# A change to a kernel

A Trainium2 kernel in raw Bass. Each change is traced through the code before it is run; then its result is given, and at the end why.

## The inputs

From the reference program:

~~~python
kernel_name = 'mk_dlrm_tower_d1_rec_r8_59fab8'
~~~

The reference program's inputs, by name, type and shape:

~~~text
dense_ctx: float32 [512, 16]
ids: int32 [512, 39]
tbl_0: float32 [1250, 64]
tbl_1: float32 [12500, 64]
tbl_2: float32 [1250, 64]
tbl_3: float32 [1250, 64]
tbl_4: float32 [1000, 64]
tbl_5: float32 [1000, 64]
tbl_6: float32 [125000, 64]
tbl_7: float32 [12500, 64]
tbl_8: float32 [1250, 64]
tbl_9: float32 [125000, 64]
tbl_10: float32 [1250, 64]
tbl_11: float32 [1000, 64]
tbl_12: float32 [12500, 64]
tbl_13: float32 [1000, 64]
tbl_14: float32 [1000, 64]
tbl_15: float32 [12500, 64]
tbl_16: float32 [1000, 64]
tbl_17: float32 [125000, 64]
tbl_18: float32 [1250, 64]
tbl_19: float32 [1000, 64]
tbl_20: float32 [12500, 64]
tbl_21: float32 [1250, 64]
tbl_22: float32 [1000, 64]
tbl_23: float32 [1250, 64]
tbl_24: float32 [1000, 64]
tbl_25: float32 [1250, 64]
tbl_26: float32 [1000, 64]
tbl_27: float32 [1250, 64]
tbl_28: float32 [1000, 64]
tbl_29: float32 [12500, 64]
tbl_30: float32 [1250, 64]
tbl_31: float32 [1000, 64]
tbl_32: float32 [1250, 64]
tbl_33: float32 [12500, 64]
tbl_34: float32 [1250, 64]
tbl_35: float32 [1250, 64]
tbl_36: float32 [1000, 64]
tbl_37: float32 [1000, 64]
tbl_38: float32 [1000, 64]
W_top1: float32 [757, 512]
b_top1: float32 [512]
W_top2: float32 [512, 256]
b_top2: float32 [256]
W_top3: float32 [256, 1]
~~~

## The kernel

This version passes the check below.

~~~python
from contextlib import ExitStack
import numpy as np
import concourse.bass as bass
from concourse import mybir
P = 128
BATCH, NUM_FIELDS, DIM, DENSE = 512, 39, 64, 16
HIDDEN1, HIDDEN2 = 512, 256
TILES = BATCH // P
SPLIT = 3
SET = 32
BLOCKS = {0: 10, 1: 98, 2: 10, 3: 10, 4: 8, 5: 8, 6: 977, 7: 98, 8: 10, 9: 977, 10: 10, 11: 8, 12: 98,
          13: 8, 14: 8, 15: 98, 16: 8, 17: 977, 18: 10, 19: 8, 20: 98, 21: 10, 22: 8, 23: 10, 24: 8,
          25: 10, 26: 8, 27: 10, 28: 8, 29: 98, 30: 10, 31: 8, 32: 10, 33: 98, 34: 10, 35: 10, 36: 8,
          37: 8, 38: 8}
WIDE, NARROW = 10, 8
SMALL = [f for f in range(NUM_FIELDS) if BLOCKS[f] == WIDE] + [f for f in range(NUM_FIELDS) if BLOCKS[f] == NARROW]
LARGE = [f for f in range(NUM_FIELDS) if BLOCKS[f] > WIDE]
NS, NL = len(SMALL), len(LARGE)
GROUPS = [(0, 2, WIDE), (2, 4, WIDE), (6, 4, WIDE), (10, 4, WIDE),
          (14, 5, NARROW), (19, 4, NARROW), (23, 3, NARROW), (26, 3, NARROW)]
FIRST_BLOCK = [sum(n * b for _, n, b in GROUPS[:g]) for g in range(len(GROUPS) + 1)]
ALL_BLOCKS = FIRST_BLOCK[-1]
SET_START = [0, 10, 19, NS]
PLACE = {}
for _i, _f in enumerate(SMALL):
    _s = max(s for s in range(3) if SET_START[s] <= _i)
    PLACE[_f] = SET * _s + SPLIT * (_i - SET_START[_s])
for _i, _f in enumerate(LARGE):
    PLACE[_f] = SET * 3 + SPLIT * _i
CHUNK_PAIRS = [128, 128, 128, 128, 118, 111]
CHUNK_ROWS = CHUNK_PAIRS[:-1] + [CHUNK_PAIRS[-1] + DENSE + 1]
CHUNKS = len(CHUNK_PAIRS)
def chunks_of_pairs():
    small = {f: n for n, f in enumerate(SMALL)}
    late = [GROUPS[g][0] for g in (5, 6, 7)]
    both_small, one_large = [[], [], [], []], [[], [], [], []]
    for i in range(NUM_FIELDS):
        for j in range(i + 1, NUM_FIELDS):
            stage = sum(max(small.get(i, -1), small.get(j, -1)) >= n for n in late)
            (both_small if i in small and j in small else one_large)[stage].append((i, j))
    queue = both_small[0][:128] + one_large[0] + both_small[0][128:]
    for stage in range(1, 4):
        queue += both_small[stage] + one_large[stage]
    chunks = [queue[sum(CHUNK_PAIRS[:c]):sum(CHUNK_PAIRS[:c + 1])] for c in range(CHUNKS)]
    assert len(queue) == sum(CHUNK_PAIRS) == NUM_FIELDS * (NUM_FIELDS - 1) // 2
    return chunks
STEPS = [((0,), 0, 4), ((1, 2), 0, 2), ((3,), 0, 2), ((1, 2, 3), 2, 3), ((4,), 0, 3), ((5,), 0, 3),
         ((1, 2, 3, 4), 3, 4), ((5,), 3, 4)]
EARLY = 3
TURNS = [(0, 64, 0, 4), (96, 128, 0, 2), (64, 96, 0, 4), (96, 128, 2, 3), (64, 96, 0, 4), (64, 96, 0, 4),
         (96, 128, 3, 4)]
def build(nc, ids, tables, large, consts, selectors, quad_w, w1, w2, dense_t, out):
    fp32, bf16, i32 = mybir.dt.float32, mybir.dt.bfloat16, mybir.dt.int32
    ALU, ACT, AX = mybir.AluOpType, mybir.ActivationFunctionType, mybir.AxisListType
    with ExitStack() as ctx:
        def sb(name, shape, dt):
            return ctx.enter_context(nc.sbuf_tensor(name, shape, dt))
        def sem(name):
            return ctx.enter_context(nc.semaphore(name))
        n_ids = TILES * NS
        ids_sb = sb("ids_sb", [P, TILES * NL + 2 * n_ids], i32)
        gather_ids = ids_sb[:, 0:TILES * NL]
        block_ids = ids_sb[:, TILES * NL:TILES * NL + n_ids]
        flat_ids = ids_sb[:, TILES * NL + n_ids:]
        block_of = sb("block_of", [P, n_ids], i32)
        row_of = sb("row_of", [P, n_ids], i32)
        row_sq = sb("row_sq", [P, n_ids], i32)
        row_sq_digit = sb("row_sq_digit", [P, 2, n_ids], i32)
        digits = sb("digits", [P, 3, n_ids], bf16)
        query = sb("query", [3, NS * BATCH], bf16)
        quad_w_sb = sb("quad_w_sb", [3, P], bf16)
        consts_sb = sb("consts_sb", [P, 1 + WIDE + 4], fp32)
        one_minus_sq = consts_sb[:, 0:1]
        block_iota = consts_sb[:, 1:1 + WIDE]
        b2_sb = consts_sb[:, 1 + WIDE:3 + WIDE]
        w3_sb = consts_sb[:, 3 + WIDE:5 + WIDE]
        sel_sb = sb("sel_sb", [P, 2 * CHUNKS + 1, P], bf16)
        ident = sel_sb[:, 2 * CHUNKS, :]
        tables_sb = sb("tables_sb", [P, ALL_BLOCKS, DIM], fp32)
        gathered = sb("gathered", [P, TILES, NL, DIM], fp32)
        row_sums = sb("row_sums", [P, ALL_BLOCKS], fp32)
        row_rest = sb("row_rest", [P, ALL_BLOCKS], fp32)
        row_parts = sb("row_parts", [P, SPLIT * ALL_BLOCKS], bf16)
        large_sums = sb("large_sums", [P, TILES, NL], fp32)
        large_rest = sb("large_rest", [P, TILES, NL], fp32)
        onehot = sb("onehot", [P, NS, BATCH], bf16)
        mask = sb("mask", [P, TILES * ALL_BLOCKS], bf16)
        masked = sb("masked", [P, 2, 512], fp32)
        parts = sb("parts", [P, TILES, P], bf16)
        parts_t = sb("parts_t", [P, BATCH], bf16)
        left = sb("left", [P, 2, 512], fp32)
        z = sb("z", [P, CHUNKS, BATCH], fp32)
        w1_sb = sb("w1_sb", [P, CHUNKS, HIDDEN1], fp32)
        w2_sb = sb("w2_sb", [P, HIDDEN1 // P, HIDDEN2], fp32)
        h1 = sb("h1", [P, HIDDEN1 // P, BATCH], fp32)
        h2 = sb("h2", [P, HIDDEN2 // P, BATCH], fp32)
        warm = sb("warm", [P, 1], fp32)
        y = sb("y", [1, BATCH], fp32)
        h1_ps = ctx.enter_context(nc.psum_tensor("h1_ps", [P, HIDDEN1 // P, 512], fp32))
        pair_ps = ctx.enter_context(nc.psum_tensor("pair_ps", [P, 2, 512], fp32))
        look_ps = ctx.enter_context(nc.psum_tensor("look_ps", [P, 512], fp32))
        turn_ps = ctx.enter_context(nc.psum_tensor("turn_ps", [P, 512], fp32))
        turn_bf = [ps.bitcast(bf16) for ps in [turn_ps[:, :]] * (len(TURNS) - 1) + [pair_ps[:, 0, :]]]
        h2_ps = [look_ps, turn_ps]
        y_ps = pair_ps[0:1, 1, :]
        ids_loaded = sem("ids_loaded")
        consts_loaded = sem("consts_loaded")
        quad_w_loaded = sem("quad_w_loaded")
        sel_loaded = sem("sel_loaded")
        tables_loaded = [sem(f"tables_loaded_{g}") for g in range(len(GROUPS))]
        w1_loaded = [sem(f"w1_loaded_{n}") for n in range(3)]
        w2_loaded = sem("w2_loaded")
        dense_loaded = sem("dense_loaded")
        query_loaded = sem("query_loaded")
        rows_gathered = [sem(f"rows_gathered_{t}") for t in range(TILES)]
        out_stored = sem("out_stored")
        zeros_set = sem("zeros_set")
        dve_steps = sem("dve_steps")
        digits_ready = sem("digits_ready")
        quads_ready = sem("quads_ready")
        onehots_ready = sem("onehots_ready")
        row_parts_ready = sem("row_parts_ready")
        lookups_ready = sem("lookups_ready")
        lookups_masked = sem("lookups_masked")
        small_parts_ready = sem("small_parts_ready")
        large_parts_ready = sem("large_parts_ready")
        turned = sem("turned")
        parts_t_ready = sem("parts_t_ready")
        pairs_selected = sem("pairs_selected")
        left_copied = sem("left_copied")
        z_ready = sem("z_ready")
        layer1_done = sem("layer1_done")
        h1_ready_act = sem("h1_ready_act")
        h1_ready_dve = sem("h1_ready_dve")
        layer2_done = sem("layer2_done")
        h2_ready_act = sem("h2_ready_act")
        h2_ready_dve = sem("h2_ready_dve")
        layer3_done = sem("layer3_done")
        y_ready = sem("y_ready")
        block = ctx.enter_context(nc.Block())
        @block.sync
        def _(sp):
            sp.dma_start(ids_sb[:, :], ids).then_inc(ids_loaded, 16)
            def load_tables(g):
                if g >= 2:
                    sp.wait_ge(tables_loaded[g - 2], 16)
                part = slice(FIRST_BLOCK[g], FIRST_BLOCK[g + 1])
                sp.dma_start(tables_sb[:, part, :], tables[:, part, :]).then_inc(tables_loaded[g], 16)
            def load_w1(n, first, end):
                sp.dma_start(w1_sb[:, first:end, :], w1[:, first:end, :]).then_inc(w1_loaded[n], 16)
            load_tables(0)
            sp.wait_ge(digits_ready, 1)
            for k in range(3):
                sp.dma_start(query[k:k + 1, :].rearrange("k (p n) -> k p n", p=P), digits[:, k, :])\
                  .then_inc(query_loaded, 16)
            load_tables(1)
            load_tables(2)
            load_tables(3)
            sp.dma_start(sel_sb[:, :, :], selectors).then_inc(sel_loaded, 16)
            load_tables(4)
            load_w1(0, 0, 3)
            load_tables(5)
            load_tables(6)
            load_w1(1, 3, 5)
            load_tables(7)
            load_w1(2, 5, 6)
            sp.dma_start(z[CHUNK_PAIRS[-1]:CHUNK_ROWS[-1], CHUNKS - 1, :], dense_t).then_inc(dense_loaded, 16)
            sp.dma_start(w2_sb[:, :, :], w2).then_inc(w2_loaded, 16)
            sp.wait_ge(y_ready, 1)
            sp.dma_start(out.rearrange("b a -> a b"), y[:, :]).then_inc(out_stored, 16)
            sp.wait_ge(out_stored, 16)
        @block.gpsimd
        def _(pool):
            pool.memset(parts[:, :, :], 0.0).then_inc(zeros_set, 1)
            pool.memset(parts_t[:, :], 0.0).then_inc(zeros_set, 1)
            pool.wait_ge(ids_loaded, 16)
            for t in range(TILES):
                for n in range(NL):
                    k = t * NL + n
                    pool.indirect_dma_start(
                        out=gathered[:, t, n, :], out_offset=None, in_=large[n],
                        in_offset=bass.IndirectOffsetOnAxis(ap=gather_ids[:, k:k + 1], axis=0))\
                        .then_inc(rows_gathered[t], 16)
        @block.scalar
        def _(act):
            act.dma_start(consts_sb[:, :], consts).then_inc(consts_loaded, 16)
            act.dma_start(quad_w_sb[:, :], quad_w).then_inc(quad_w_loaded, 16)
            act.wait_ge(consts_loaded, 16)
            nc.scalar.activation(warm[:, :], one_minus_sq, ACT.Relu)
            for f in range(NS):
                act.wait_ge(quads_ready, f + 1)
                nc.scalar.activation(onehot[:, f, :], pair_ps[:, f % 2, :], ACT.Relu, bias=one_minus_sq)\
                  .then_inc(onehots_ready, 1)
            def copy_turn(n):
                c0, c1, t0, t1 = TURNS[n]
                act.wait_ge(turned, n + 1)
                if n == 0:
                    act.wait_ge(zeros_set, 2)
                nc.scalar.activation(parts_t[c0:c1, t0 * P:t1 * P], turn_bf[n][c0:c1, t0 * P:t1 * P],
                                     ACT.Copy)\
                  .then_inc(parts_t_ready, 1)
            def copy_left(n):
                chunks, t0, t1 = STEPS[n]
                width = len(chunks) * (t1 - t0) * P
                act.wait_ge(pairs_selected, n + 1)
                if n >= 2:
                    act.wait_ge(z_ready, n - 1)
                nc.scalar.activation(left[:, n % 2, 0:width], pair_ps[:, 0, 0:width], ACT.Copy)\
                  .then_inc(left_copied, 1)
            def relu1(n, t0, t1):
                act.wait_ge(layer1_done, n + 1)
                nc.scalar.activation(h1[:, 0:2, t0 * P:t1 * P], h1_ps[:, 0:2, t0 * P:t1 * P], ACT.Relu)\
                  .then_inc(h1_ready_act, 1)
            def relu2(n, t0, t1):
                act.wait_ge(layer2_done, 2 * n + 1)
                nc.scalar.activation(h2[:, 0, t0 * P:t1 * P], h2_ps[0][:, t0 * P:t1 * P], ACT.Relu,
                                     bias=b2_sb[:, 0:1]).then_inc(h2_ready_act, 1)
            copy_turn(0)
            copy_left(0)
            copy_turn(1)
            copy_left(1)
            copy_turn(2)
            copy_left(2)
            copy_turn(3)
            copy_left(3)
            copy_turn(4)
            copy_left(4)
            copy_turn(5)
            copy_left(5)
            copy_turn(6)
            relu1(0, 0, EARLY)
            copy_left(6)
            copy_left(7)
            relu2(0, 0, EARLY)
            relu1(1, EARLY, TILES)
            relu2(1, EARLY, TILES)
        @block.tensor
        def _(pe):
            def quads(g):
                first, count, _ = GROUPS[g]
                for f in range(first, first + count):
                    if f >= 2:
                        pe.wait_ge(onehots_ready, f - 1)
                    nc.tensor.matmul(pair_ps[:, f % 2, :], quad_w_sb[:, :], query[:, f * BATCH:(f + 1) * BATCH],
                                     start=True, stop=True).then_inc(quads_ready, 1)
            def lookups(g):
                first, count, blocks = GROUPS[g]
                n = SPLIT * blocks
                pe.wait_ge(row_parts_ready, g + 1)
                pe.wait_ge(onehots_ready, first + count)
                if g >= 1:
                    pe.wait_ge(lookups_masked, g)
                for t in range(TILES):
                    for f in range(count):
                        at = (t * count + f) * n
                        src = SPLIT * FIRST_BLOCK[g] + f * n
                        last = nc.tensor.matmul(look_ps[:, at:at + n], onehot[:, first + f, t * P:(t + 1) * P],
                                                row_parts[:, src:src + n], start=True, stop=True)
                last.then_inc(lookups_ready, 1)
            def turn(n):
                c0, c1, t0, t1 = TURNS[n]
                for t in range(t0, t1):
                    last = nc.tensor.transpose(turn_bf[n][c0:c1, t * P:(t + 1) * P], parts[:, t, c0:c1], ident)
                last.then_inc(turned, 1)
            def select(n):
                chunks, t0, t1 = STEPS[n]
                w = (t1 - t0) * P
                rows = 64 if n == 0 else P
                if n >= 1:
                    pe.wait_ge(z_ready, n)
                for side in range(2):
                    for i, c in enumerate(chunks):
                        last = nc.tensor.matmul(pair_ps[:, side, i * w:(i + 1) * w], sel_sb[0:rows, 2 * c + side, :],
                                                parts_t[0:rows, t0 * P:t1 * P], start=True, stop=True)
                last.then_inc(pairs_selected, 1)
            def layer1(n):
                chunks, t0, t1 = STEPS[n]
                pe.wait_ge(z_ready, n + 1)
                for c in chunks:
                    rows = CHUNK_ROWS[c]
                    for m in range(HIDDEN1 // P):
                        last = nc.tensor.matmul(h1_ps[:, m, t0 * P:t1 * P], w1_sb[0:rows, c, m * P:(m + 1) * P],
                                                z[0:rows, c, t0 * P:t1 * P], start=(n == 0), stop=(c == CHUNKS - 1),
                                                skip_group_check=True)
                if CHUNKS - 1 in chunks:
                    last.then_inc(layer1_done, 1)
            def layer2(n, t0, t1):
                pe.wait_ge(h1_ready_act, n + 1)
                for m in range(HIDDEN2 // P):
                    for k in range(HIDDEN1 // P):
                        if m == 0 and k == 2:
                            pe.wait_ge(h1_ready_dve, n + 1)
                        last = nc.tensor.matmul(h2_ps[m][:, t0 * P:t1 * P], w2_sb[:, k, m * P:(m + 1) * P],
                                                h1[:, k, t0 * P:t1 * P], start=(k == 0), stop=(k == HIDDEN1 // P - 1))
                    last.then_inc(layer2_done, 1)
            def layer3(n, t0, t1):
                for k in range(HIDDEN2 // P):
                    pe.wait_ge(h2_ready_act if k == 0 else h2_ready_dve, n + 1)
                    last = nc.tensor.matmul(y_ps[:, t0 * P:t1 * P], w3_sb[:, k:k + 1],
                                            h2[:, k, t0 * P:t1 * P], start=(k == 0), stop=(k == HIDDEN2 // P - 1))
                last.then_inc(layer3_done, 1)
            pe.wait_ge(quad_w_loaded, 16)
            pe.wait_ge(query_loaded, 3 * 16)
            quads(0)
            quads(1)
            for g in range(5):
                quads(g + 2)
                if g == 4:
                    quads(7)
                lookups(g)
            pe.wait_ge(sel_loaded, 16)
            pe.wait_ge(small_parts_ready, 5)
            turn(0)
            pe.wait_ge(onehots_ready, NS)
            pe.wait_ge(parts_t_ready, 1)
            select(0)
            pe.wait_ge(large_parts_ready, 2)
            turn(1)
            pe.wait_ge(parts_t_ready, 2)
            select(1)
            pe.wait_ge(w1_loaded[0], 16)
            layer1(0)
            lookups(5)
            pe.wait_ge(small_parts_ready, 6)
            turn(2)
            pe.wait_ge(parts_t_ready, 3)
            select(2)
            layer1(1)
            lookups(6)
            pe.wait_ge(large_parts_ready, 3)
            turn(3)
            pe.wait_ge(parts_t_ready, 4)
            select(3)
            pe.wait_ge(w1_loaded[1], 16)
            layer1(2)
            pe.wait_ge(small_parts_ready, 7)
            turn(4)
            pe.wait_ge(parts_t_ready, 5)
            select(4)
            layer1(3)
            lookups(7)
            pe.wait_ge(small_parts_ready, 8)
            turn(5)
            pe.wait_ge(parts_t_ready, 6)
            select(5)
            layer1(4)
            pe.wait_ge(w1_loaded[2], 16)
            pe.wait_ge(dense_loaded, 16)
            layer1(5)
            pe.wait_ge(large_parts_ready, 4)
            turn(6)
            pe.wait_ge(parts_t_ready, 7)
            select(6)
            pe.wait_ge(w2_loaded, 16)
            layer2(0, 0, EARLY)
            select(7)
            layer1(6)
            layer1(7)
            layer3(0, 0, EARLY)
            layer2(1, EARLY, TILES)
            layer3(1, EARLY, TILES)
        @block.vector
        def _(dve):
            chain = [0]
            def link(instruction):
                chain[0] += 1
                instruction.then_inc(dve_steps, 1)
                dve.wait_ge(dve_steps, chain[0])
            def split(total, rest, hi, mid, lo, done, between=(lambda: None, lambda: None)):
                nc.vector.tensor_copy(hi, total).then_inc(dve_steps, 1)
                chain[0] += 1
                after_hi = chain[0]
                between[0]()
                dve.wait_ge(dve_steps, after_hi)
                nc.vector.tensor_tensor(rest, total, hi, ALU.subtract).then_inc(dve_steps, 1)
                chain[0] += 1
                after_rest = chain[0]
                between[1]()
                dve.wait_ge(dve_steps, after_rest)
                link(nc.vector.tensor_copy(mid, rest))
                nc.vector.tensor_tensor(lo, rest, mid, ALU.subtract).then_inc(done, 1)
            def sum_rows(g):
                part = slice(FIRST_BLOCK[g], FIRST_BLOCK[g + 1])
                dve.wait_ge(tables_loaded[g], 16)
                link(nc.vector.tensor_reduce(row_sums[:, part], tables_sb[:, part, :], op=ALU.add, axis=AX.X))
            def split_rows(g, between=(lambda: None, lambda: None)):
                _, count, blocks = GROUPS[g]
                a, b = FIRST_BLOCK[g], FIRST_BLOCK[g + 1]
                by_part = row_parts[:, SPLIT * a:SPLIT * b].rearrange("p (f s c) -> p f s c", s=SPLIT, c=blocks)
                split(row_sums[:, a:b].rearrange("p (f c) -> p f c", c=blocks),
                      row_rest[:, a:b].rearrange("p (f c) -> p f c", c=blocks),
                      by_part[:, :, 0, :], by_part[:, :, 1, :], by_part[:, :, 2, :], row_parts_ready, between)
            def keep_block(g):
                _, count, blocks = GROUPS[g]
                n = TILES * count
                keep = mask[:, TILES * FIRST_BLOCK[g]:TILES * FIRST_BLOCK[g + 1]].rearrange("p (n c) -> p n c", c=blocks)
                dve.wait_ge(lookups_ready, g + 1)
                nc.vector.tensor_tensor(
                    masked[:, g % 2, 0:n * SPLIT * blocks].rearrange("p (n s c) -> p n s c", s=SPLIT, c=blocks),
                    look_ps[:, 0:n * SPLIT * blocks].rearrange("p (n s c) -> p n s c", s=SPLIT, c=blocks),
                    keep.unsqueeze(2).to_broadcast([P, n, SPLIT, blocks]), ALU.mult).then_inc(lookups_masked, 1)
            def sum_blocks(g):
                first, count, blocks = GROUPS[g]
                place = PLACE[SMALL[first]]
                dve.wait_ge(lookups_masked, g + 1)
                with nc.allow_low_precision(reason="a sum of one bfloat16 value and zeros is exact"):
                    nc.vector.tensor_reduce(
                        parts[:, :, place:place + SPLIT * count],
                        masked[:, g % 2, 0:TILES * count * SPLIT * blocks]
                        .rearrange("p (t m c) -> p t m c", t=TILES, c=blocks),
                        op=ALU.add, axis=AX.X).then_inc(small_parts_ready, 1)
            def large_parts(t):
                dve.wait_ge(rows_gathered[t], NL * 16)
                link(nc.vector.tensor_reduce(large_sums[:, t, :], gathered[:, t, :, :], op=ALU.add, axis=AX.X))
                by_part = parts[:, t, 3 * SET:3 * SET + SPLIT * NL].rearrange("p (f s) -> p f s", s=SPLIT)
                split(large_sums[:, t, :], large_rest[:, t, :], by_part[:, :, 0], by_part[:, :, 1], by_part[:, :, 2],
                      large_parts_ready)
            def multiply_pairs(n):
                chunks, t0, t1 = STEPS[n]
                w = (t1 - t0) * P
                rows = min(CHUNK_PAIRS[c] for c in chunks) if len(chunks) == 1 else P
                cols = slice(0, len(chunks) * w)
                dve.wait_ge(left_copied, n + 1)
                nc.vector.tensor_tensor(
                    z[0:rows, chunks[0]:chunks[0] + len(chunks), t0 * P:t1 * P],
                    pair_ps[0:rows, 1, cols].rearrange("p (c w) -> p c w", w=w),
                    left[0:rows, n % 2, cols].rearrange("p (c w) -> p c w", w=w), ALU.mult).then_inc(z_ready, 1)
            def relu1(n, t0, t1):
                dve.wait_ge(layer1_done, n + 1)
                nc.vector.tensor_scalar(h1[:, 2:4, t0 * P:t1 * P], h1_ps[:, 2:4, t0 * P:t1 * P], 0.0, None, ALU.max)\
                  .then_inc(h1_ready_dve, 1)
            def relu2(n, t0, t1):
                dve.wait_ge(layer2_done, 2 * n + 2)
                nc.vector.tensor_scalar(h2[:, 1, t0 * P:t1 * P], h2_ps[1][:, t0 * P:t1 * P], b2_sb[:, 1:2], 0.0,
                                        ALU.add, ALU.max).then_inc(h2_ready_dve, 1)
            dve.wait_ge(ids_loaded, 16)
            link(nc.vector.tensor_scalar(row_of[:, :], flat_ids, P - 1, None, ALU.bitwise_and))
            nc.vector.tensor_copy(digits[:, 2, :], row_of[:, :])
            link(nc.vector.tensor_tensor(row_sq[:, :], row_of[:, :], row_of[:, :], ALU.mult))
            nc.vector.tensor_scalar(row_sq_digit[:, 0, :], row_sq[:, :], 7, None, ALU.logical_shift_right)
            link(nc.vector.tensor_scalar(row_sq_digit[:, 1, :], row_sq[:, :], P - 1, None, ALU.bitwise_and))
            nc.vector.tensor_copy(digits[:, 0:2, :], row_sq_digit[:, :, :]).then_inc(digits_ready, 1)
            link(nc.vector.tensor_scalar(block_of[:, :], block_ids, 7, None, ALU.logical_shift_right))
            dve.wait_ge(consts_loaded, 16)
            n_wide = GROUPS[3][0] + GROUPS[3][1]
            for a, b, blocks in ((0, n_wide, WIDE), (n_wide, NS, NARROW)):
                n = TILES * (b - a)
                at = TILES * WIDE * a
                link(nc.vector.tensor_tensor(
                    mask[:, at:at + n * blocks].rearrange("p (n c) -> p n c", c=blocks),
                    block_of[:, TILES * a:TILES * b].unsqueeze(2).to_broadcast([P, n, blocks]),
                    block_iota[:, 0:blocks].unsqueeze(1).to_broadcast([P, n, blocks]), ALU.is_equal))
            dve.wait_ge(zeros_set, 2)
            sum_rows(0)
            split_rows(0)
            for g in range(1, 6):
                sum_rows(g)
                split_rows(g, (lambda: keep_block(g - 1), lambda: sum_blocks(g - 1)))
                if g == 4:
                    large_parts(0)
            large_parts(1)
            multiply_pairs(0)
            sum_rows(6)
            multiply_pairs(1)
            split_rows(6, (lambda: keep_block(5), lambda: sum_blocks(5)))
            multiply_pairs(2)
            sum_rows(7)
            split_rows(7, (lambda: keep_block(6), lambda: sum_blocks(6)))
            large_parts(2)
            multiply_pairs(3)
            keep_block(7)
            sum_blocks(7)
            multiply_pairs(4)
            multiply_pairs(5)
            large_parts(3)
            relu1(0, 0, EARLY)
            multiply_pairs(6)
            multiply_pairs(7)
            relu2(0, 0, EARLY)
            relu1(1, EARLY, TILES)
            relu2(1, EARLY, TILES)
            dve.wait_ge(layer3_done, 2)
            nc.vector.tensor_copy(y[:, :], y_ps).then_inc(y_ready, 1)
def kernel(**inputs):
    import ml_dtypes
    import concourse.bacc as bacc
    from concourse.bass_utils import run_bass_kernel_spmd
    a = {k: np.asarray(v) for k, v in inputs.items()}
    for f in range(NUM_FIELDS):
        assert -(-a[f"tbl_{f}"].shape[0] // P) == BLOCKS[f]
    ids = a["ids"]
    by_tile = ids.reshape(TILES, P, NUM_FIELDS).transpose(1, 0, 2)
    ids_all = np.concatenate(
        [by_tile[:, :, LARGE].reshape(P, -1)]
        + [by_tile[:, :, SMALL[s:s + n]].reshape(P, -1) for s, n, _ in GROUPS]
        + [np.ascontiguousarray(ids[:, SMALL].T).reshape(P, -1)], axis=1)
    def blocked(f):
        rows = a[f"tbl_{f}"]
        padded = np.zeros((BLOCKS[f] * P, DIM), rows.dtype)
        padded[:rows.shape[0]] = rows
        return padded.reshape(BLOCKS[f], P, DIM).transpose(1, 0, 2)
    tables = np.concatenate([blocked(f) for f in SMALL], axis=1)
    chunks = chunks_of_pairs()
    number = {}
    for i in range(NUM_FIELDS):
        for j in range(i + 1, NUM_FIELDS):
            number[i, j] = len(number)
    w1 = np.zeros((P, CHUNKS, HIDDEN1), np.float32)
    selectors = np.zeros((P, 2 * CHUNKS + 1, P), ml_dtypes.bfloat16)
    for c, pairs in enumerate(chunks):
        w1[:len(pairs), c] = a["W_top1"][[number[p] for p in pairs]]
        for r, pair in enumerate(pairs):
            for side in range(2):
                selectors[PLACE[pair[side]]:PLACE[pair[side]] + SPLIT, 2 * c + side, r] = 1
    selectors[:, 2 * CHUNKS] = np.eye(P)
    w1[CHUNK_PAIRS[-1]:CHUNK_ROWS[-1] - 1, CHUNKS - 1] = a["W_top1"][len(number):]
    w1[CHUNK_ROWS[-1] - 1, CHUNKS - 1] = a["b_top1"]
    dense_t = np.concatenate([a["dense_ctx"].T, np.ones((1, BATCH), np.float32)])
    w2 = a["W_top2"].reshape(HIDDEN1 // P, P, HIDDEN2).transpose(1, 0, 2)
    q = np.arange(P)
    consts = np.concatenate([(1 - q * q)[:, None], np.tile(np.arange(WIDE), (P, 1)),
                             a["b_top2"].reshape(-1, P).T, a["W_top3"].reshape(-1, P).T], axis=1).astype(np.float32)
    quad_w = np.stack([np.full(P, -128), np.full(P, -1), 2 * q]).astype(ml_dtypes.bfloat16)
    arrays = {"ids": ids_all, "tables": tables}
    arrays.update({f"large_{f}": a[f"tbl_{f}"] for f in LARGE})
    arrays.update(consts=consts, selectors=selectors, quad_w=quad_w, w1=w1, w2=w2, dense_t=dense_t)
    arrays = {k: np.ascontiguousarray(v) for k, v in arrays.items()}
    nc = bacc.Bacc("TRN2", target_bir_lowering=False, num_devices=1)
    ap = {k: nc.dram_tensor(k, v.shape, mybir.dt.from_np(v.dtype), kind="ExternalInput").ap()
          for k, v in arrays.items()}
    out = nc.dram_tensor("out", (BATCH, 1), mybir.dt.float32, kind="ExternalOutput").ap()
    build(nc, ap["ids"], ap["tables"], [ap[f"large_{f}"] for f in LARGE], ap["consts"], ap["selectors"],
          ap["quad_w"], ap["w1"], ap["w2"], ap["dense_t"], out)
    result = run_bass_kernel_spmd(nc, [arrays], core_ids=[0])
    return result.results[0]["out"]
~~~

## The check

Each version is built for the chip and then run in the instruction-level simulator with its race detector on. The run must end, and the outputs must be finite and agree with the reference within bounds. A version can fail by a data race, a semaphore race, a deadlock, NaN or inf, wrong values, a read of memory that it has not written, or a refusal by the build. The simulator fills memory that was never written with NaN and refuses most reads of bytes that still belong to an earlier tile.

## Change 1, to the kernel above

~~~diff
--- before.py
+++ after.py
@@ -148,16 +148,9 @@
                 sp.dma_start(tables_sb[:, part, :], tables[:, part, :]).then_inc(tables_loaded[g], 16)
             def load_w1(n, first, end):
                 sp.dma_start(w1_sb[:, first:end, :], w1[:, first:end, :]).then_inc(w1_loaded[n], 16)
-            load_tables(0)
-            sp.wait_ge(digits_ready, 1)
-            for k in range(3):
-                sp.dma_start(query[k:k + 1, :].rearrange("k (p n) -> k p n", p=P), digits[:, k, :])\
-                  .then_inc(query_loaded, 16)
-            load_tables(1)
-            load_tables(2)
-            load_tables(3)
+            for g in range(5):
+                load_tables(g)
             sp.dma_start(sel_sb[:, :, :], selectors).then_inc(sel_loaded, 16)
-            load_tables(4)
             load_w1(0, 0, 3)
             load_tables(5)
             load_tables(6)
@@ -187,6 +180,10 @@
             act.dma_start(quad_w_sb[:, :], quad_w).then_inc(quad_w_loaded, 16)
             act.wait_ge(consts_loaded, 16)
             nc.scalar.activation(warm[:, :], one_minus_sq, ACT.Relu)
+            act.wait_ge(digits_ready, 1)
+            for k in range(3):
+                act.dma_start(query[k:k + 1, :].rearrange("k (p n) -> k p n", p=P), digits[:, k, :])\
+                   .then_inc(query_loaded, 16)
             for f in range(NS):
                 act.wait_ge(quads_ready, f + 1)
                 nc.scalar.activation(onehot[:, f, :], pair_ps[:, f % 2, :], ACT.Relu, bias=one_minus_sq)\
@@ -317,18 +314,19 @@
             pe.wait_ge(large_parts_ready, 2)
             turn(1)
             pe.wait_ge(parts_t_ready, 2)
+            lookups(5)
             select(1)
             pe.wait_ge(w1_loaded[0], 16)
             layer1(0)
-            lookups(5)
             pe.wait_ge(small_parts_ready, 6)
             turn(2)
+            lookups(6)
             pe.wait_ge(parts_t_ready, 3)
             select(2)
             layer1(1)
-            lookups(6)
             pe.wait_ge(large_parts_ready, 3)
             turn(3)
+            lookups(7)
             pe.wait_ge(parts_t_ready, 4)
             select(3)
             pe.wait_ge(w1_loaded[1], 16)
@@ -338,7 +336,6 @@
             pe.wait_ge(parts_t_ready, 5)
             select(4)
             layer1(3)
-            lookups(7)
             pe.wait_ge(small_parts_ready, 8)
             turn(5)
             pe.wait_ge(parts_t_ready, 6)
@@ -403,6 +400,8 @@
                 first, count, blocks = GROUPS[g]
                 place = PLACE[SMALL[first]]
                 dve.wait_ge(lookups_masked, g + 1)
+                if g >= 6:
+                    dve.wait_ge(turned, 2 * g - 9)
                 with nc.allow_low_precision(reason="a sum of one bfloat16 value and zeros is exact"):
                     nc.vector.tensor_reduce(
                         parts[:, :, place:place + SPLIT * count],
~~~

### Trace

1. The hunks in diff order.
 - SP: the three `query` DMAs leave SP. `load_tables(0..4)` become one loop, and the `sel_sb` load now follows `load_tables(4)`. Touched: `digits_ready`, `query_loaded`, `tables_loaded`, `sel_loaded`.
 - ACT: after the `warm` activation it waits `digits_ready` >= 1 and issues the three `query` DMAs.
 - PE: `lookups(5)` moves ahead of `select(1)`, `lookups(6)` to just after `turn(2)`, and `lookups(7)` to just after `turn(3)`. The last was after `layer1(3)`. Touched: `look_ps`, `row_parts_ready`, `lookups_masked`, `lookups_ready`.
 - DVE: in `sum_blocks`, `g >= 6` adds `wait_ge(turned, 2 * g - 9)`, which is 3 for g=6 and 5 for g=7.

2. SP loop. `if g >= 2: sp.wait_ge(tables_loaded[g - 2], 16)` gives no wait at g=0 and 1, then waits on loads 0, 1 and 2 for g=2, 3 and 4. Each of these semaphores gets one DMA of 16, issued earlier on the same queue. The removed SP wait on `digits_ready` guarded only the query DMAs, and it travels with them. No SP wait now depends on a compute engine until `y_ready`.

3. Query DMAs on ACT. The source is `digits[:, k, :]`, int-valued bf16, copied without a cast into bf16 `query`, so a DMA from ACT is legal. Does `digits_ready` cover all three rows? Row 2 comes from `nc.vector.tensor_copy(digits[:, 2, :], row_of[:, :])`. Rows 0 and 1 come from the later copy that increments `digits_ready`. Between them stand two linked DVE instructions whose completion is awaited, and the VectorE queue is strict FIFO as the Trainium skill's PSUM page states, so row 2 is finished before the increment. Nothing writes `digits` afterwards. The reader waits `pe.wait_ge(query_loaded, 3 * 16)`. The total of three DMAs is exactly 48, so that wait needs every one of them complete.

4. Could ACT stall on `digits_ready`? ACT first waits `consts_loaded`, filled by its own DMA. DVE reaches `digits_ready` after waiting only `ids_loaded`, whose DMA is SP's first instruction. DVE's own `consts_loaded` wait comes later, and that DMA is already issued. ACT's first onehot wait needs `quads_ready`, which needs `query_loaded`, and the DMAs precede it on ACT. No cycle.

5. `lookups(5)`. It waits `row_parts_ready` 6, `onehots_ready` 26 and `lookups_masked` 5. DVE's loop for g=1..5 ends with `split_rows(5, ...)`. That gives `row_parts_ready` = 6, and `keep_block(4)` gives `lookups_masked` = 5, all before `multiply_pairs(0)`. `keep_block(4)` needs `lookups(4)`, earlier on PE. All 26 onehots were already awaited ahead of `select(0)`. So it runs without any `select(1)` result. Does it overwrite `look_ps` while DVE reads it? `lookups_masked` 5 is the completion of the last read, `keep_block(4)`.

6. `lookups(6)`. It waits `row_parts_ready` 7 and `lookups_masked` 6, both from `split_rows(6, (keep_block(5), sum_blocks(5)))`. DVE reaches that after `multiply_pairs(1)`, which needs `left_copied` 2, so ACT's `copy_left(1)`, so `pairs_selected` 2 from `select(1)`. `select(1)` is before `lookups(6)` on PE and needs `z_ready` 1 from `multiply_pairs(0)`. `keep_block(5)` needs `lookups_ready` 6, issued at step 5's place. `sum_blocks(5)` has no new wait, since 5 < 6. So PE can get through; PE had already awaited `small_parts_ready` 6. `select(2)` follows, and `multiply_pairs(2)` follows `split_rows(6)` on DVE in the same direction.

7. `lookups(7)`. It waits `row_parts_ready` 8 and `lookups_masked` 7 from `split_rows(7)`. Before that DVE runs `multiply_pairs(2)` (needs `select(2)`, already issued), `sum_rows(7)` (a load only), `keep_block(6)` (needs `lookups(6)`) and `sum_blocks(6)`, which now waits `turned` 3. `turn(2)`, the third turn, precedes `lookups(6)` on PE. `large_parts_ready` 3, awaited by PE before `turn(3)`, comes from `large_parts(2)` after `split_rows(7)`, and neither requires `turn(3)`. Satisfiable.

8. The new wait at g=7: `turned` >= 5, the completion of `turn(4)`. DVE order is `multiply_pairs(3)`, `keep_block(7)`, `sum_blocks(7)`, `multiply_pairs(4)`. Does `turn(4)` need anything behind the wait? PE reaches it through `select(3)` (`z_ready` 3), `layer1(2)` (`z_ready` 3, `w1_loaded[1]`) and `small_parts_ready` 7. Seven is `sum_blocks(6)`, and `z_ready` 3 is `multiply_pairs(2)`; both are earlier. `parts_t_ready` 4 comes from ACT's `copy_turn(3)`, which needs `turned` 4. Before it stands `copy_left(2)`, needing `pairs_selected` 3 and `z_ready` 1. No cycle. Afterwards `select(4)` needs `z_ready` 4 from `multiply_pairs(3)`, which is before the DVE wait as well, and `turn(5)` needs `small_parts_ready` 8.

9. The hazard created by the earlier lookups: does `sum_blocks` write `parts` while a turn reads it? Set 2 starts at small index 19, column 64. Group 5 writes columns 64:76, group 6 76:85, group 7 85:94. Turns 2, 4 and 5 read columns 64:96 of all four tiles.
 - Group 5: turns 0 and 1 read 0:64 and 96:128, so there is no overlap, and `turn(2)` waits `small_parts_ready` 6.
 - Group 6: must follow `turn(2)`; `turned` 3 says that. `turn(4)` waits 7.
 - Group 7: formerly `lookups(7)` stood behind `turn(4)`, and that ordering is now gone. `turned` 5 restores it. `turn(5)` waits 8.
 `turn(3)` reads columns 96:128 only, so it does not meet group 7. `turned` is incremented only by PE matmul-class instructions completing in program order, so 5 cannot be reached without `turn(4)`.

10. Other buffers. `masked[:, g % 2]`: `keep_block(7)` reuses slot 1 after `sum_blocks(5)`, in the unchanged DVE order, with `small_parts_ready` 6 awaited by PE before `turn(2)` and so before `lookups(7)`. Slot 0 for g=6: `sum_blocks(4)` is followed by linked DVE instructions. `look_ps` is next used as `h2_ps[0]` in `layer2(0)`, behind PE's `small_parts_ready` 8 wait and so behind `keep_block(7)`. `turn_ps` and `parts_t` keep their waits: each `turn` still follows the `parts_t_ready` wait of the preceding one, and each copy overwriting `parts_t` still follows the selects ahead of its turn on PE.

11. PSUM. The tensors occupy 4 + 2 + 1 + 1 = 8 banks, so `look_ps` shares none. The `start=True` of moved lookups clears written-bits only in its own bank and cannot disturb the open accumulations in `h1_ps`. Lookup widths are unchanged: group 5 uses 4*4*24 = 384 columns, groups 6 and 7 use 288.

12. Forecast. No deadlock was found in any of the three moved lookups or two new waits. The riskiest access is `sum_blocks(7)` writing `parts` columns 85:94 while `turn(4)` could be reading them; `dve.wait_ge(turned, 2 * g - 9)` with value 5 closes it. The change should pass.

Verdict before the run: it passes the check (chance of passing: 95 in 100).

### Result

The version passed the check.

## Why change 1 passed

A near version failed with a data race:

~~~text
RaceCondition: Single-core race (core 0)
WRITE(parts) without proper synchronization with prior op READ(parts) which is PE instruction #187, but this WRITE is only synchronized with PE instructions through #182.
Prior Instruction I-573 :  PE Matmult wait:S[small_parts_ready]>=7 out=[dt.bfloat16@turn_ps_set+65536:[[1024, 32], [1, 128]]] in=[dt.bfloat16@sel_sb_set+1536:[[1664, 128], [1, 128]], dt.bfloat16@parts_set+64:[[512, 128], [1, 32]]] start_tensor_calc=True stop_tensor_calc=True is_transpose=True tile_size=(128, 32) tile_position=(0, 64) 
[cut]
~~~

From that version to this one:

~~~diff
--- before.py
+++ after.py
@@ -401,4 +401,6 @@
                 place = PLACE[SMALL[first]]
                 dve.wait_ge(lookups_masked, g + 1)
+                if g >= 6:
+                    dve.wait_ge(turned, 2 * g - 9)
                 with nc.allow_low_precision(reason="a sum of one bfloat16 value and zeros is exact"):
                     nc.vector.tensor_reduce(
~~~

The change was most likely to break at `sum_blocks(7)`, which writes `parts` columns 85:94. `turn(4)` reads columns 64:96 of every tile. Before the change, `lookups(7)` stood after `turn(4)` on PE, so the `lookups_ready` count that `keep_block(7)` awaits also proved that `turn(4)` had finished. Moving `lookups(7)` to just after `turn(3)` removes that proof. `dve.wait_ge(turned, 2 * g - 9)`, which is 5 at g=7, puts it back, because the fifth `turned` increment is on the last transpose of `turn(4)`.

The near version differs by that wait alone. Its message names a WRITE of `parts` against a PE transpose that reads `parts_set+64`, waiting `small_parts_ready` >= 7, which is `turn(4)`. The writer is likely `sum_blocks(7)`. Its PE knowledge ends at #182. That fits the last matmul of `select(3)`, learned through `multiply_pairs(3)`; four `layer1(2)` matmuls follow, then #187.

The deciding rule comes from the code and the message: a write must wait on something that follows another engine's earlier read. The Trainium skill's tensor-engine page adds that matmuls complete in program order. At g=6 the wait for 3 adds nothing, since `lookups(6)` already follows `turn(2)` on PE.

On a chip. No chip run of this version is shown, and a pass in the simulator leaves that open.

The trace in hindsight. The forecast was right. Step 9 decided it: it found the lost order between `turn(4)` and `sum_blocks(7)` and the wait that restores it.

Step 5 is false in "`onehots_ready` 26": group 5 is (19, 4), so `lookups(5)` waits for 23. Its "All 26 onehots" is also wrong, since the wait ahead of `select(0)` is for NS = 29; the conclusion there stands.

Step 9 credits `turned` 3 for group 6, where `lookups_ready` 7 already gives that order.

The pass settles, for the simulator, the deadlock doubts of steps 4 to 8 and the overlap doubts of steps 9 and 10.

To carry over. When a producer's instruction is moved earlier on one engine, list which reads its completion semaphore had been proving finished for a later writer, and check that a new wait names the last of those reads.
